# Work moved off the vector engine: input residue split and layer-norm apply go to GpSimd and ScalarE, with the softmax order on VectorE and the split schedule shifted

A Trainium2 kernel in raw Bass, reviewed for correctness before it was run.

## The reference

~~~python
import numpy as np
import jax
import jax.numpy as jnp
def _softmax(x, axis=-1):
    return jax.nn.softmax(x, axis=axis)
def _gelu(x):
    return jax.nn.gelu(x, approximate=True)
def _silu(x):
    return jax.nn.silu(x)
def _sigmoid(x):
    return jax.nn.sigmoid(x)
def _layernorm(x, axis=-1, eps=1e-05):
    m = jnp.mean(x, axis=axis, keepdims=True)
    v = jnp.var(x, axis=axis, keepdims=True)
    return (x - m) / jnp.sqrt(v + eps)
def _scatter_add(tgt, idx, src, axis=0):
    return tgt.at[idx].add(src)
def _segment_sum(src, seg, n):
    return jax.ops.segment_sum(src, seg, n)
kernel_name = 'mk_adj_resnorm_d1_adj_r2_5a28fe'
def setup_inputs(seed: int=0):
    np.random.seed(seed)
    _w = jnp.asarray
    def _rec_inputs():
        import jax
        import jax.numpy as jnp
        _gk = jax.random.key(seed)
        x = 7.22e-05 + 1 * jax.random.normal(jax.random.fold_in(_gk, 1), (128, 128, 512), jnp.float32)
        _a = jax.random.bernoulli(jax.random.fold_in(_gk, 2), 0.125, (128, 128, 128))
        _a = jnp.logical_or(_a, jnp.swapaxes(_a, -1, -2))
        _a = jnp.logical_or(_a, jnp.eye(128, dtype=bool))
        _af = _a.astype(jnp.float32)
        _af = _af * jax.random.uniform(jax.random.fold_in(_gk, 3), (128, 128, 128), jnp.float32, 0.05, 4.42607)
        adj = _af
        return (x, adj)
    x, adj = _rec_inputs()
    def _L0_gnn_setup():
        import jax, jax.numpy as jnp
        import numpy as np
        NUM_HEADS = 16
        key = jax.random.key(seed)
        ks = jax.random.split(key, 7)
        B, N, D = (16, 256, 512)
        return {'x': jax.random.normal(ks[0], (B, N, D), dtype=jnp.float32), 'spatial_encoding': jax.random.normal(ks[1], (B, N, N), dtype=jnp.float32), 'edge_encoding': jax.random.normal(ks[2], (B, N, N), dtype=jnp.float32), 'Wq': jax.random.normal(ks[3], (D, D), dtype=jnp.float32) * D ** (-0.5), 'Wk': jax.random.normal(ks[4], (D, D), dtype=jnp.float32) * D ** (-0.5), 'Wv': jax.random.normal(ks[5], (D, D), dtype=jnp.float32) * D ** (-0.5), 'Wo': jax.random.normal(ks[6], (D, D), dtype=jnp.float32) * D ** (-0.5)}
    _L0_gnn_all = _L0_gnn_setup()
    _L0_gnn_in = {k: v for k, v in _L0_gnn_all.items() if k in ('Wq', 'Wk', 'Wv', 'Wo')}
    del _L0_gnn_all
    return {'x': x, 'adj': adj, 'L0_gnn_Wq': _L0_gnn_in['Wq'], 'L0_gnn_Wk': _L0_gnn_in['Wk'], 'L0_gnn_Wv': _L0_gnn_in['Wv'], 'L0_gnn_Wo': _L0_gnn_in['Wo']}
def reference(x, adj, L0_gnn_Wq, L0_gnn_Wk, L0_gnn_Wv, L0_gnn_Wo):
    import jax
    import jax.numpy as jnp
    def _L0_gnn_ref(x, spatial_encoding, edge_encoding, Wq, Wk, Wv, Wo):
        import jax, jax.numpy as jnp
        import numpy as np
        NUM_HEADS = 16
        B, N, D = x.shape
        H = NUM_HEADS
        hd = D // H
        scale = D ** (-0.5)
        def split_heads(t):
            return t.reshape(B, N, H, hd).transpose(0, 2, 1, 3)
        q = split_heads(x @ Wq.T)
        k = split_heads(x @ Wk.T)
        v = split_heads(x @ Wv.T)
        bias = (spatial_encoding + edge_encoding)[:, None]
        a = jnp.einsum('bhnd,bhmd->bhnm', q, k) * scale + bias
        row_nonzero = jnp.any(a != 0, axis=-1, keepdims=True)
        a = jnp.where(row_nonzero, a, -jnp.inf)
        p = jax.nn.softmax(a, axis=-1)
        p = jnp.where(jnp.isnan(p), 0.0, p)
        o = jnp.einsum('bhnm,bhmd->bhnd', p, v)
        o = o.transpose(0, 2, 1, 3).reshape(B, N, D)
        return o @ Wo.T
    x = _layernorm(x + _L0_gnn_ref(x, adj, adj, L0_gnn_Wq, L0_gnn_Wk, L0_gnn_Wv, L0_gnn_Wo), axis=-1)
    return x
_drawn_inputs = setup_inputs
def setup_inputs(seed=0):
    import zlib
    import numpy as np
    out = dict(_drawn_inputs(seed))
    spreads = {}
    factors = {}
    for name, (base, spread) in spreads.items():
        noise = np.random.default_rng([zlib.crc32(name.encode()), seed]).standard_normal(out[name].shape)
        drawn = base * np.exp(spread * noise) if base else spread * noise
        out[name] = jnp.asarray(drawn.astype(out[name].dtype))
    for name, factor in factors.items():
        out[name] = (out[name] * factor).astype(out[name].dtype)
    return out
~~~

## The kernel before

This version passed the check below.

~~~python
from contextlib import ExitStack
import concourse.bass as bass
from concourse import mybir
F32 = mybir.dt.float32
F32R = mybir.dt.float32r
ALU = mybir.AluOpType
ACT = mybir.ActivationFunctionType
AX = mybir.AxisListType
P = 128
GRAPHS = 128
NODES = 128
D = 512
HEADS = 16
HD = D // HEADS
CH = D // P
TILES = CH
TH = HEADS // TILES
GG = 4
GROUPS = GRAPHS // GG
SPG = TILES * GG
PAIR = 2
STEPS = PAIR * SPG
ITERS = GROUPS // PAIR
SCALE = float(D) ** -0.5
EPS = 1e-5
BIG = 3.0e38
INF = float("inf")
PLAN = [("q", 1, 0), ("v", 0, 1), ("v", 1, 1), ("k", 2, 0),
        ("q", 2, 0), ("o", 0, -1), ("o", 1, -1), ("k", 3, 0),
        ("q", 3, 0), ("o", 2, -1), ("o", 3, -1), ("k", 0, 1),
        ("q", 0, 1), ("v", 2, 1), ("v", 3, 1), ("k", 1, 1)]
FIRST = [("k", 0), ("q", 0), ("v", 0), ("v", 1), ("v", 2), ("v", 3), ("k", 1)]
ORDER = "kqvo"
WEIGHT = {"q": 0, "k": 1, "v": 2, "o": 3}
SPLIT_AT = 11
LN_LAG = 6
DRAIN = 10 + LN_LAG + 1
class Step:
    def __init__(self, m, r):
        self.m, self.r = m, r
        self.r16 = r % SPG
        self.par = (r // SPG) % PAIR
        self.t = self.r16 // GG
        self.i = r % GG
    def times(self, per, const):
        return self.m * per + const
    def _count(self, per, const, most):
        n = self.m * per + const
        if isinstance(self.m, int) and not 0 < n <= most:
            return None
        return n
    def quad(self, lag):
        return self._count(STEPS, self.r - lag + 1, GROUPS * SPG)
    def phase(self, lag):
        return self._count(PAIR * TILES, self.r // GG - lag + 1, GROUPS * TILES)
    def group(self, ahead):
        return self._count(PAIR, self.r // SPG + ahead + 1, GROUPS)
    def product(self, lag):
        r = self.r - lag
        kind, index, ahead = PLAN[r % SPG]
        g = r // SPG + ahead
        n = self._count(PAIR * GG, GG * g + index + 1, GRAPHS)
        return None if n is None else (kind, index, g % PAIR, n)
def o_slot(tile, par):
    return tile if tile or not par else TILES
def build(nc, xt_d, x_d, adj_d, wq_d, wk_d, wv_d, wo_d, out_d):
    ctx = ExitStack()
    with ctx:
        def sb(name, shape, dt=F32):
            return ctx.enter_context(nc.sbuf_tensor(name, shape, dt))
        def bank(name):
            return ctx.enter_context(nc.psum_tensor(name, [P, 512], F32))
        def sem(name):
            return ctx.enter_context(nc.semaphore(name))
        w_hi = sb("w_hi", [P, 4, CH, D], F32R)
        w_lo = sb("w_lo", [P, 4, CH, D], F32R)
        xt_raw = sb("xt_raw", [P, 2, 512])
        xt_hi = sb("xt_hi", [P, PAIR, CH, 512], F32R)
        xt_lo = sb("xt_lo", [P, PAIR, CH, 512], F32R)
        q_hi = sb("q_hi", [P, 2, 512], F32R)
        q_lo = sb("q_lo", [P, 2, 512], F32R)
        k_hi = sb("k_hi", [P, 512], F32R)
        k_lo = sb("k_lo", [P, 512], F32R)
        kd_hi = sb("kd_hi", [P, 2, GG, TH * NODES], F32R)
        kd_lo = sb("kd_lo", [P, 2, GG, TH * NODES], F32R)
        v_sb = sb("v_sb", [P, PAIR, GG, D])
        x_sb = sb("x_sb", [P, GG, D])
        adj_sb = sb("adj_sb", [P, PAIR, GG, NODES])
        neg_a = sb("neg_a", [P, 2, TH, NODES])
        e_sb = sb("e_sb", [P, 2, TH, NODES])
        e_t = sb("e_t", [P, 2, TH, NODES])
        o_hi = sb("o_hi", [P, TILES + 1, 512], F32R)
        o_lo = sb("o_lo", [P, TILES + 1, 512], F32R)
        ident = sb("ident", [P, P])
        constants = sb("constants", [P, 4])
        ones, eps, minus_half, one_and_half = (constants[:, c:c + 1] for c in range(4))
        neg_max = sb("neg_max", [P, 2, TH])
        neg_min = sb("neg_min", [P, 2, TH])
        sums = sb("sums", [P, 2, TH])
        recip = sb("recip", [P, 2, TH])
        abs_max = sb("abs_max", [P, 2, TH])
        nonzero = sb("nonzero", [P, 2, TH])
        r_inv = sb("r_inv", [P, 2, TH])
        ln_stats = sb("ln_stats", [P, 6])
        mean_var = sb("mean_var", [P, GG, 2])
        ln_tmp = sb("ln_tmp", [P, 6])
        rstd = sb("rstd", [P, GG])
        ps_w = [bank("ps_w0"), bank("ps_w1")]
        ps_s = [bank("ps_s0"), bank("ps_s1")]
        ps_t = [bank("ps_t0"), bank("ps_t1")]
        ps_o = [bank("ps_o0"), bank("ps_o1")]
        consts = sem("consts")
        CONSTS = 6
        zeroed = sem("zeroed")
        w_loaded = {(kind, c): sem(f"w{kind}_loaded{c}") for kind in ORDER for c in range(CH)}
        w_hi_done = sem("w_hi_done")
        w_lo_done = sem("w_lo_done")
        xt_staged = {(g, c): sem(f"xt_staged{g}{c}") for g in range(PAIR) for c in range(CH)}
        xt_loaded = [sem(f"xt_loaded{n}") for n in range(2)]
        x_loaded = sem("x_loaded")
        adj_loaded = [sem(f"adj_loaded{n}") for n in range(PAIR)]
        adj_done = sem("adj_done")
        xt_hi_done = sem("xt_hi_done")
        xt_lo_done = sem("xt_lo_done")
        made = {kind: sem(f"{kind}_made") for kind in "qkvo"}
        v_copied = sem("v_copied")
        q_hi_done = sem("q_hi_done")
        q_lo_done = sem("q_lo_done")
        k_hi_done = sem("k_hi_done")
        k_lo_done = sem("k_lo_done")
        kd_done = sem("kd_done")
        scores_done = sem("scores_done")
        biased = sem("biased")
        min_done = sem("min_done")
        exp_done = sem("exp_done")
        turned = sem("turned")
        turned_copied = sem("turned_copied")
        values_done = sem("values_done")
        abs_done = sem("abs_done")
        nonzero_done = sem("nonzero_done")
        recip_done = sem("recip_done")
        r_done = sem("r_done")
        normalised = sem("normalised")
        o_hi_done = sem("o_hi_done")
        o_lo_done = sem("o_lo_done")
        added = sem("added")
        stats_done = sem("stats_done")
        mean_done = sem("mean_done")
        pool_step = sem("pool_step")
        rstd_done = sem("rstd_done")
        normed = sem("normed")
        stored = sem("stored")
        def iterations(eng, step):
            for r in range(STEPS):
                step(Step(0, r))
            with eng.Fori(1, ITERS - 1) as m:
                for r in range(STEPS):
                    step(Step(m, r))
            for r in range(STEPS + DRAIN):
                step(Step(ITERS - 1, r))
        w_stage = {"k": v_sb[:, 1], "q": x_sb[:, :, :], "v": v_sb[:, 0], "o": v_sb[:, 1]}
        xt_stage = {(g, c): buffer[:, c % 2].rearrange("p a b -> p (a b)")
                    for g, c, buffer in ((0, 0, neg_a), (0, 1, neg_a), (0, 2, e_sb), (0, 3, e_sb), (1, 0, e_t), (1, 1, e_t))}
        xt_stage[1, 2] = xt_raw[:, 0, :]
        xt_stage[1, 3] = xt_raw[:, 1, :]
        block = ctx.enter_context(nc.Block())
        @block.sync
        def _(sp):
            def stage_w(kind, c):
                sp.dma_start(w_stage[kind][:, c], {"q": wq_d, "k": wk_d, "v": wv_d, "o": wo_d}[kind][:, c]
                             ).then_inc(w_loaded[kind, c], 16)
            def stage_chunk(g, c):
                sp.dma_start(xt_stage[g, c], xt_d[g, c]).then_inc(xt_staged[g, c], 16)
            for c in range(CH):
                stage_chunk(0, c)
                stage_w("k", c)
            for c in range(CH):
                stage_w("q", c)
            for c in range(CH):
                stage_w("v", c)
            sp.dma_start(adj_sb[:, 0], adj_d[0]).then_inc(adj_loaded[0], 16)
            for c in range(CH):
                stage_chunk(1, c)
            for c in range(CH):
                if c == 0:
                    sp.wait_ge(w_hi_done, CH)
                    sp.wait_ge(w_lo_done, CH)
                stage_w("o", c)
            def step(s):
                g = s.r // SPG
                for c in range(CH):
                    if s.r16 == (0 if c < 2 else SPLIT_AT + c - 1) and (n := s.group(2)) is not None:
                        before = s.times(PAIR * CH, CH * (g + 2) + c - 1)
                        sp.wait_ge(xt_hi_done, before)
                        sp.wait_ge(xt_lo_done, before)
                        sp.dma_start(xt_raw[:, c % 2, :], xt_d[n - 1, c]).then_inc(xt_loaded[c % 2], 16)
                if s.r16 == 0 and (n := s.group(1)) is not None:
                    if (n1 := s.quad(1)) is not None:
                        sp.wait_ge(biased, n1)
                    sp.dma_start(adj_sb[:, 1 - s.par], adj_d[n - 1]).then_inc(adj_loaded[1 - s.par], 16)
                if (p := s.product(LN_LAG)) is not None and p[0] == "o":
                    sp.wait_ge(normed, p[3])
                    sp.dma_start(out_d[s.times(PAIR, (s.r - LN_LAG) // SPG - 1), :, p[1], :],
                                 x_sb[:, p[1], :]).then_inc(stored, 16)
                if s.r16 == 1 and (n := s.group(-1)) is not None:
                    if s.group(-2) is not None:
                        sp.wait_ge(stored, s.times(16 * GG * PAIR, 16 * GG * (g - 1)))
                    sp.dma_start(x_sb[:, :, :], x_d[n - 1]).then_inc(x_loaded, 16)
            sp.wait_ge(w_hi_done, 2 * CH)
            sp.wait_ge(w_lo_done, 2 * CH)
            iterations(sp, step)
            sp.wait_ge(stored, 16 * GRAPHS)
        @block.gpsimd
        def _(pool):
            pool.memset(ident[:, :], 0.0).then_inc(consts, 1)
            pool.memset(ones, 1.0).then_inc(consts, 1)
            pool.memset(eps, EPS).then_inc(consts, 1)
            pool.memset(minus_half, -0.5).then_inc(consts, 1)
            pool.memset(one_and_half, 1.5).then_inc(consts, 1)
            pool.memset(kd_hi[:, :, :, :].bitcast(F32), 0.0).then_inc(zeroed, 1)
            pool.wait_ge(consts, 5)
            pool.affine_select(out=ident[:, :], in_=ident[:, :], compare_op=ALU.not_equal, fill=1.0,
                               base=0, pattern=[[-1, P]], channel_multiplier=1).then_inc(consts, 1)
            def spread(slot):
                for dense, diagonal in ((k_hi, kd_hi), (k_lo, kd_lo)):
                    for h in range(TH):
                        rows = slice(HD * h, HD * (h + 1))
                        out = diagonal[rows, slot, :, h * NODES:(h + 1) * NODES]
                        block = dense[rows, :].bitcast(F32).rearrange("p (g n) -> p g n", g=GG)
                        if dense is k_hi and h == 0:
                            pool.tensor_tensor(out, block, constants[rows, 0:1].unsqueeze(2).to_broadcast([HD, GG, NODES]),
                                               ALU.mult)
                        else:
                            last = pool.tensor_scalar(out, block, 1.0, 0.0, ALU.mult, ALU.add)
                last.then_inc(kd_done, 1)
            pool.wait_ge(zeroed, 2)
            pool.wait_ge(consts, CONSTS)
            pool.wait_ge(k_hi_done, 1)
            pool.wait_ge(k_lo_done, 1)
            spread(0)
            def latest(s, kind, lag):
                for more in range(lag, lag + 2 * SPG):
                    if (p := s.product(more)) is not None and p[0] == kind:
                        return p[3]
            def step(s):
                if (p := s.product(1)) is not None and p[0] == "k":
                    pool.wait_ge(k_hi_done, p[3])
                    pool.wait_ge(k_lo_done, p[3])
                    if (n1 := s.quad(1)) is not None:
                        pool.wait_ge(scores_done, n1)
                    if (n1 := latest(s, "o", 4)) is not None:
                        pool.wait_ge(rstd_done, n1)
                    spread(p[1] % 2)
                if (p := s.product(3)) is not None and p[0] == "o":
                    i = p[1]
                    ve, y, vy, vyy, half, rest = (ln_tmp[:, c:c + 1] for c in range(6))
                    before = GG * ((s.r - 3) // SPG - 1) + i
                    def own(c):
                        pool.wait_ge(pool_step, s.times(6 * PAIR * GG, 6 * before + c))
                    pool.wait_ge(kd_done, latest(s, "k", 1))
                    pool.wait_ge(mean_done, p[3])
                    pool.tensor_tensor(ve, mean_var[:, i, 1:2], eps, ALU.add).then_inc(pool_step, 1)
                    own(1)
                    pool.tensor_tensor(y, ve, minus_half, ALU.pow).then_inc(pool_step, 1)
                    own(2)
                    pool.tensor_tensor(vy, ve, y, ALU.mult).then_inc(pool_step, 1)
                    own(3)
                    pool.tensor_tensor(vyy, vy, y, ALU.mult).then_inc(pool_step, 1)
                    own(4)
                    pool.tensor_tensor(half, vyy, minus_half, ALU.mult).then_inc(pool_step, 1)
                    own(5)
                    pool.tensor_tensor(rest, half, one_and_half, ALU.add).then_inc(pool_step, 1)
                    own(6)
                    pool.tensor_tensor(rstd[:, i:i + 1], y, rest, ALU.mult).then_inc(rstd_done, 1)
            iterations(pool, step)
        @block.tensor
        def _(pe):
            def split_product(out, chunks, lhs_hi, lhs_lo, rhs_hi, rhs_lo, before=None):
                for c in range(chunks):
                    if before:
                        before(c)
                    pe.matmul(out, lhs_lo(c), rhs_hi(c), start=(c == 0), stop=False)
                    pe.matmul(out, lhs_hi(c), rhs_lo(c), start=False, stop=False)
                for c in range(chunks):
                    last = pe.matmul(out, lhs_hi(c), rhs_hi(c), start=False, stop=(c == chunks - 1))
                return last
            def weight_product(kind, index, par, out, before=None):
                w, cols = WEIGHT[kind], slice(index * P, (index + 1) * P)
                if kind in "qk":
                    last = split_product(out, CH, lambda c: w_hi[:, w, c, cols], lambda c: w_lo[:, w, c, cols],
                                         lambda c: xt_hi[:, par, c, :], lambda c: xt_lo[:, par, c, :], before)
                elif kind == "v":
                    last = split_product(out, CH, lambda c: xt_hi[:, par, c, cols], lambda c: xt_lo[:, par, c, cols],
                                         lambda c: w_hi[:, w, c, :], lambda c: w_lo[:, w, c, :], before)
                else:
                    last = split_product(out, CH, lambda c: o_hi[:, o_slot(c, par), cols],
                                         lambda c: o_lo[:, o_slot(c, par), cols],
                                         lambda c: w_hi[:, w, c, :], lambda c: w_lo[:, w, c, :], before)
                last.then_inc(made[kind], 1)
            released = {"v": v_copied, "k": k_lo_done, "q": q_lo_done, "o": added}
            for u, (kind, index) in enumerate(FIRST):
                def before(c):
                    n = CH * ORDER.index(kind) + c + 1
                    if kind == "k":
                        pe.wait_ge(xt_hi_done, c + 1)
                        pe.wait_ge(xt_lo_done, c + 1)
                    pe.wait_ge(w_hi_done, n)
                    pe.wait_ge(w_lo_done, n)
                if u >= 2:
                    k2, i2 = FIRST[u - 2]
                    pe.wait_ge(released[k2], i2 + 1)
                weight_product(kind, index, 0, ps_w[(u + 1) % 2][:, :], before if index == 0 else None)
            pe.wait_ge(consts, CONSTS)
            def step(s):
                b = s.r % 2
                if s.quad(0) is not None:
                    if s.i == 0:
                        pe.wait_ge(kd_done, s.phase(0))
                        pe.wait_ge(q_lo_done, s.phase(0))
                    if (n := s.quad(2)) is not None:
                        pe.wait_ge(biased, n)
                    slot, nodes = s.t % 2, slice(s.i * NODES, (s.i + 1) * NODES)
                    split_product(ps_s[b][:, :], 1, lambda c: q_hi[:, slot, nodes], lambda c: q_lo[:, slot, nodes],
                                  lambda c: kd_hi[:, slot, s.i, :], lambda c: kd_lo[:, slot, s.i, :]
                                  ).then_inc(scores_done, 1)
                if (n := s.quad(2)) is not None:
                    if (n4 := s.quad(4)) is not None:
                        pe.wait_ge(turned_copied, n4)
                    pe.wait_ge(normalised, n)
                    for h in range(TH):
                        last = pe.transpose(ps_t[b][:, h * P:(h + 1) * P], e_sb[:, b, h, :], ident[:, :])
                    last.then_inc(turned, 1)
                if (p := s.product(0)) is not None:
                    kind, index, par, n = p
                    for lag in range(2, SPG, 2):
                        if (p2 := s.product(lag)) is not None:
                            pe.wait_ge(released[p2[0]], p2[3])
                            break
                    if kind == "v" and index == 0:
                        pe.wait_ge(xt_hi_done, s.times(PAIR * CH, CH * (s.r // SPG + 2)))
                        pe.wait_ge(xt_lo_done, s.times(PAIR * CH, CH * (s.r // SPG + 2)))
                    if kind == "o" and index == 0:
                        if not isinstance(s.m, int) or s.m == 0:
                            pe.wait_ge(w_hi_done, 4 * CH)
                            pe.wait_ge(w_lo_done, 4 * CH)
                        pe.wait_ge(o_hi_done, s.times(PAIR * TILES, TILES * (s.r // SPG)))
                        pe.wait_ge(o_lo_done, s.times(PAIR * TILES, TILES * (s.r // SPG)))
                    weight_product(kind, index, par, ps_w[b][:, :])
                if (n := s.quad(2)) is not None:
                    r2 = s.r - 2
                    par, t, i = (r2 // SPG) % PAIR, (r2 % SPG) // GG, r2 % GG
                    if r2 % SPG < GG:
                        pe.wait_ge(v_copied, s.times(PAIR * GG, GG * (r2 // SPG) + i + 1))
                    if i == 0 and (n1 := s.phase(2)) is not None:
                        pe.wait_ge(o_lo_done, n1)
                    pe.wait_ge(turned_copied, n)
                    for h in range(TH):
                        cols = slice((TH * t + h) * HD, (TH * t + h + 1) * HD)
                        last = pe.matmul(ps_o[(r2 // GG) % 2][HD * h:HD * (h + 1), i * P:(i + 1) * P], v_sb[:, par, i, cols],
                                         e_t[:, b, h, :], start=True, stop=True)
                    last.then_inc(values_done, 1)
            iterations(pe, step)
        @block.scalar
        def _(act):
            def copy(out, in_, scale=1.0):
                return act.activation(out, in_, ACT.Copy, scale=scale)
            def take(kind, index, par, n, in_, later):
                act.wait_ge(made[kind], n)
                if kind == "v":
                    copy(v_sb[:, par, index, :], in_).then_inc(v_copied, 1)
                elif kind == "q":
                    copy(q_hi[:, index % 2, :], in_, SCALE).then_inc(q_hi_done, 1)
                elif kind == "k":
                    if later:
                        act.wait_ge(kd_done, n - 1)
                    copy(k_hi[:, :], in_).then_inc(k_hi_done, 1)
            def weight_hi(kind, c):
                act.wait_ge(w_loaded[kind, c], 16)
                copy(w_hi[:, WEIGHT[kind], c, :], w_stage[kind][:, c]).then_inc(w_hi_done, 1)
            def staged_hi(g, c):
                act.wait_ge(xt_staged[g, c], 16)
                copy(xt_hi[:, g, c, :], xt_stage[g, c]).then_inc(xt_hi_done, 1)
            def first(u):
                kind, index = FIRST[u]
                take(kind, index, 0, index + 1, ps_w[(u + 1) % 2][:, :], False)
            for c in range(CH):
                staged_hi(0, c)
                weight_hi("k", c)
            for c in range(CH):
                weight_hi("q", c)
            first(0)
            for c in range(CH):
                weight_hi("v", c)
            first(1)
            first(2)
            for c in range(CH):
                staged_hi(1, c)
            first(3)
            for c in range(CH):
                weight_hi("o", c)
            first(4)
            first(5)
            def step(s):
                b = s.r % 2
                if (p := s.product(1)) is not None and p[0] != "o":
                    kind, index, par, n = p
                    if isinstance(s.m, int) and s.m == 0 and (kind, par, index) == ("v", 1, 0):
                        act.wait_ge(w_lo_done, 4 * CH)
                    take(kind, index, par, n, ps_w[1 - b][:, :], True)
                if (n := s.quad(2)) is not None:
                    if (n4 := s.quad(4)) is not None:
                        act.wait_ge(values_done, n4)
                    act.wait_ge(turned, n)
                    copy(e_t[:, b].rearrange("p a b -> p (a b)"), ps_t[b][:, :]).then_inc(turned_copied, 1)
                if (n := s.quad(0)) is not None:
                    if (n2 := s.quad(2)) is not None:
                        act.wait_ge(turned, n2)
                    act.wait_ge(biased, n)
                    for h in range(TH):
                        last = act.activation(e_sb[:, b, h, :], neg_a[:, b, h, :], ACT.Exp, scale=-1.0,
                                              bias=neg_max[:, b, h:h + 1],
                                              accum_out=sums[:, b, h:h + 1])
                    last.then_inc(exp_done, 1)
                c = s.r16 - SPLIT_AT
                if 0 <= c < CH and s.group(2) is not None:
                    g = s.r // SPG
                    if c == 0:
                        act.wait_ge(made["q"], s.times(PAIR * TILES, TILES * (g + 1)))
                    act.wait_ge(xt_loaded[c % 2], s.times(16 * PAIR * 2, 16 * (2 * g + c // 2 + 1)))
                    copy(xt_hi[:, s.par, c, :], xt_raw[:, c % 2, :]).then_inc(xt_hi_done, 1)
                if s.i == 2 and (n := s.phase(1)) is not None:
                    f = s.r // GG - 1
                    g, t = f // TILES, f % TILES
                    free = s._count(PAIR * GG, GG * (g if t else g - 1), GRAPHS)
                    if free is not None:
                        act.wait_ge(made["o"], free)
                    act.wait_ge(values_done, s.quad(3))
                    copy(o_hi[:, o_slot(t, g % PAIR), :], ps_o[f % 2][:, :]).then_inc(o_hi_done, 1)
            iterations(act, step)
        @block.vector
        def _(dve):
            def rest(out, whole, hi):
                return dve.tensor_tensor(out, whole, hi.bitcast(F32), ALU.subtract)
            def x_lo(par, c, n, whole):
                dve.wait_ge(xt_hi_done, n)
                rest(xt_lo[:, par, c, :], whole, xt_hi[:, par, c, :]).then_inc(xt_lo_done, 1)
            def double_adj(par):
                adj = adj_sb[:, par].rearrange("p a b -> p (a b)")
                dve.tensor_scalar(adj, adj, 2.0, None, ALU.mult).then_inc(adj_done, 1)
            def take_lo(kind, index, n, in_, later):
                if kind == "q":
                    dve.wait_ge(q_hi_done, n)
                    dve.scalar_tensor_tensor(out=q_lo[:, index % 2, :], in0=in_, scalar=SCALE,
                                             in1=q_hi[:, index % 2, :].bitcast(F32), op0=ALU.mult,
                                             op1=ALU.subtract).then_inc(q_lo_done, 1)
                elif kind == "k":
                    if later:
                        dve.wait_ge(kd_done, n - 1)
                    dve.wait_ge(k_hi_done, n)
                    rest(k_lo[:, :], in_, k_hi[:, :]).then_inc(k_lo_done, 1)
            def weight_lo(kind, c):
                dve.wait_ge(w_hi_done, CH * ORDER.index(kind) + c + 1)
                w = WEIGHT[kind]
                rest(w_lo[:, w, c, :], w_stage[kind][:, c], w_hi[:, w, c, :]).then_inc(w_lo_done, 1)
            dve.memset(kd_lo[:, :, :, :].bitcast(F32), 0.0).then_inc(zeroed, 1)
            for c in range(CH):
                x_lo(0, c, c + 1, xt_stage[0, c])
                weight_lo("k", c)
            for c in range(CH):
                weight_lo("q", c)
            take_lo("k", 0, 1, ps_w[1][:, :], False)
            for c in range(CH):
                weight_lo("v", c)
            take_lo("q", 0, 1, ps_w[0][:, :], False)
            for c in range(CH):
                x_lo(1, c, CH + c + 1, xt_stage[1, c])
            for c in range(CH):
                weight_lo("o", c)
            dve.wait_ge(adj_loaded[0], 16)
            double_adj(0)
            def step(s):
                b = s.r % 2
                g = s.r // SPG
                c = s.r16 - SPLIT_AT - 1
                if 0 <= c < CH and s.group(2) is not None:
                    x_lo(s.par, c, s.times(PAIR * CH, CH * (g + 2) + c + 1), xt_raw[:, c % 2, :])
                if s.i == 3 and (n := s.phase(1)) is not None:
                    f = s.r // GG - 1
                    slot = o_slot(f % TILES, (f // TILES) % PAIR)
                    dve.wait_ge(o_hi_done, n)
                    rest(o_lo[:, slot, :], ps_o[f % 2][:, :], o_hi[:, slot, :]).then_inc(o_lo_done, 1)
                if (n := s.quad(0)) is not None:
                    dve.wait_ge(scores_done, n)
                    if s.r16 == 0:
                        dve.wait_ge(adj_done, s.group(0))
                    if (n2 := s.quad(2)) is not None:
                        dve.wait_ge(exp_done, n2)
                aggr = (p := s.product(3)) is not None and p[0] == "o"
                if aggr:
                    dve.wait_ge(stats_done, p[3])
                a = 1 - b
                if (n := s.quad(1)) is not None:
                    if (n3 := s.quad(3)) is not None:
                        dve.wait_ge(abs_done, n3)
                    dve.wait_ge(biased, n)
                    dve.tensor_reduce(neg_min[:, a], neg_a[:, a], AX.X, ALU.max).then_inc(min_done, 1)
                    if (n3 := s.quad(3)) is not None:
                        dve.wait_ge(r_done, n3)
                    dve.wait_ge(exp_done, n)
                    dve.reciprocal(recip[:, a], sums[:, a]).then_inc(recip_done, 1)
                    if (n3 := s.quad(3)) is not None:
                        dve.wait_ge(nonzero_done, n3)
                    dve.wait_ge(min_done, n)
                    dve.scalar_tensor_tensor(out=abs_max[:, a], in0=neg_max[:, a], scalar=-1.0, in1=neg_min[:, a],
                                             op0=ALU.mult, op1=ALU.max).then_inc(abs_done, 1)
                if aggr:
                    dve.bn_aggr(mean_var[:, p[1], :], ln_stats[:, :]).then_inc(mean_done, 1)
                def bias(h):
                    return dve.tensor_tensor_reduce(
                        out=neg_a[:, b, h, :], in0=ps_s[b][:, h * NODES:(h + 1) * NODES],
                        in1=adj_sb[:, s.par, s.i, :], scale=-1.0, scalar=INF, op0=ALU.add, op1=ALU.min,
                        accum_out=neg_max[:, b, h:h + 1])
                if s.quad(0) is not None:
                    bias(0)
                    bias(1)
                if (n := s.quad(1)) is not None:
                    dve.wait_ge(abs_done, n)
                    dve.tensor_scalar(nonzero[:, a], abs_max[:, a], 0.0, None, ALU.is_gt).then_inc(nonzero_done, 1)
                if s.quad(0) is not None:
                    bias(2)
                    bias(3).then_inc(biased, 1)
                if (n := s.quad(1)) is not None:
                    if (n3 := s.quad(3)) is not None:
                        dve.wait_ge(normalised, n3)
                    dve.wait_ge(nonzero_done, n)
                    dve.wait_ge(recip_done, n)
                    dve.scalar_tensor_tensor(out=r_inv[:, a], in0=recip[:, a], scalar=0.0, in1=nonzero[:, a],
                                             op0=ALU.max, op1=ALU.mult).then_inc(r_done, 1)
                    dve.wait_ge(r_done, n)
                    dve.scalar_tensor_tensor(out=e_sb[:, a], in0=e_sb[:, a], scalar=BIG,
                                             in1=r_inv[:, a].unsqueeze(2).to_broadcast([P, TH, NODES]),
                                             op0=ALU.min, op1=ALU.mult).then_inc(normalised, 1)
                if (p := s.product(1)) is not None:
                    kind, index, par, n = p
                    if kind == "o":
                        if index == 0:
                            dve.wait_ge(x_loaded, s.times(16 * PAIR, 16 * ((s.r - 1) // SPG)))
                        dve.wait_ge(made["o"], n)
                        row = x_sb[:, index, :]
                        dve.tensor_tensor(row, ps_w[1 - b][:, :], row, ALU.add).then_inc(added, 1)
                    else:
                        take_lo(kind, index, n, ps_w[1 - b][:, :], True)
                if (p := s.product(2)) is not None and p[0] == "o":
                    n = p[3]
                    dve.wait_ge(added, n)
                    if not (isinstance(n, int) and n == 1):
                        dve.wait_ge(mean_done, n - 1)
                    dve.bn_stats(ln_stats[:, :], x_sb[:, p[1], :]).then_inc(stats_done, 1)
                if (p := s.product(LN_LAG)) is not None and p[0] == "o":
                    dve.wait_ge(rstd_done, p[3])
                    row = x_sb[:, p[1], :]
                    dve.tensor_scalar(row, row, mean_var[:, p[1], 0:1], rstd[:, p[1]:p[1] + 1], ALU.subtract,
                                      ALU.mult).then_inc(normed, 1)
                if s.r16 == SPLIT_AT and s.group(1) is not None:
                    dve.wait_ge(adj_loaded[1 - s.par], s.times(16, 16 * (s.par + 1)))
                    double_adj(1 - s.par)
            iterations(dve, step)
def kernel(x, adj, L0_gnn_Wq, L0_gnn_Wk, L0_gnn_Wv, L0_gnn_Wo):
    import numpy as np
    import concourse.bacc as bacc
    from concourse.bass_utils import run_bass_kernel_spmd
    x, adj = np.asarray(x), np.asarray(adj)
    def turned(w):
        return np.ascontiguousarray(np.asarray(w).T.reshape(CH, P, D).transpose(1, 0, 2))
    xg = x.reshape(GROUPS, GG, NODES, D)
    arrays = {
        "xt": np.ascontiguousarray(xg.reshape(GROUPS, GG * NODES, CH, P).transpose(0, 2, 3, 1)),
        "x": np.ascontiguousarray(xg.transpose(0, 2, 1, 3)),
        "adj": np.ascontiguousarray(adj.reshape(GROUPS, GG, NODES, NODES).transpose(0, 2, 1, 3)),
        "wq": turned(L0_gnn_Wq),
        "wk": turned(L0_gnn_Wk),
        "wv": turned(L0_gnn_Wv),
        "wo": turned(L0_gnn_Wo),
    }
    nc = bacc.Bacc("TRN2", target_bir_lowering=False, num_devices=1)
    aps = [nc.dram_tensor(name, a.shape, F32, kind="ExternalInput").ap() for name, a in arrays.items()]
    out = nc.dram_tensor("out", [GROUPS, NODES, GG, D], F32, kind="ExternalOutput").ap()
    build(nc, *aps, out)
    r = run_bass_kernel_spmd(nc, [arrays], core_ids=[0])
    got = r.results[0]["out"]
    return np.ascontiguousarray(got.transpose(0, 2, 1, 3)).reshape(GRAPHS, NODES, D)
~~~

## The change

The change relieves VectorE, the busiest engine. GpSimd now computes the low part of the transposed input (`xt_lo`), and ScalarE applies the layer norm as `Identity(rstd * x + shift)`. GpSimd prepares `shift = -mean * rstd` in a longer scalar chain. The input split starts two steps earlier (`SPLIT_AT = 9`). VectorE's short dependent softmax operations are interleaved with the four `bias` operations so that its self-waits are covered by useful work.

~~~diff
--- before.py
+++ after.py
@@ -31,9 +31,9 @@
         ("q", 0, 1), ("v", 2, 1), ("v", 3, 1), ("k", 1, 1)]
 FIRST = [("k", 0), ("q", 0), ("v", 0), ("v", 1), ("v", 2), ("v", 3), ("k", 1)]
 ORDER = "kqvo"
 WEIGHT = {"q": 0, "k": 1, "v": 2, "o": 3}
-SPLIT_AT = 11
+SPLIT_AT = 9
 LN_LAG = 6
 DRAIN = 10 + LN_LAG + 1
 class Step:
     def __init__(self, m, r):
@@ -91,10 +91,10 @@
         e_t = sb("e_t", [P, 2, TH, NODES])
         o_hi = sb("o_hi", [P, TILES + 1, 512], F32R)
         o_lo = sb("o_lo", [P, TILES + 1, 512], F32R)
         ident = sb("ident", [P, P])
-        constants = sb("constants", [P, 4])
-        ones, eps, minus_half, one_and_half = (constants[:, c:c + 1] for c in range(4))
+        constants = sb("constants", [P, 5])
+        ones, eps, minus_half, one_and_half, minus_one = (constants[:, c:c + 1] for c in range(5))
         neg_max = sb("neg_max", [P, 2, TH])
         neg_min = sb("neg_min", [P, 2, TH])
         sums = sb("sums", [P, 2, TH])
         recip = sb("recip", [P, 2, TH])
@@ -102,16 +102,17 @@
         nonzero = sb("nonzero", [P, 2, TH])
         r_inv = sb("r_inv", [P, 2, TH])
         ln_stats = sb("ln_stats", [P, 6])
         mean_var = sb("mean_var", [P, GG, 2])
-        ln_tmp = sb("ln_tmp", [P, 6])
+        ln_tmp = sb("ln_tmp", [P, 7])
         rstd = sb("rstd", [P, GG])
+        shift = sb("shift", [P, GG])
         ps_w = [bank("ps_w0"), bank("ps_w1")]
         ps_s = [bank("ps_s0"), bank("ps_s1")]
         ps_t = [bank("ps_t0"), bank("ps_t1")]
         ps_o = [bank("ps_o0"), bank("ps_o1")]
         consts = sem("consts")
-        CONSTS = 6
+        CONSTS = 7
         zeroed = sem("zeroed")
         w_loaded = {(kind, c): sem(f"w{kind}_loaded{c}") for kind in ORDER for c in range(CH)}
         w_hi_done = sem("w_hi_done")
         w_lo_done = sem("w_lo_done")
@@ -216,10 +217,11 @@
             pool.memset(ones, 1.0).then_inc(consts, 1)
             pool.memset(eps, EPS).then_inc(consts, 1)
             pool.memset(minus_half, -0.5).then_inc(consts, 1)
             pool.memset(one_and_half, 1.5).then_inc(consts, 1)
+            pool.memset(minus_one, -1.0).then_inc(consts, 1)
             pool.memset(kd_hi[:, :, :, :].bitcast(F32), 0.0).then_inc(zeroed, 1)
-            pool.wait_ge(consts, 5)
+            pool.wait_ge(consts, 6)
             pool.affine_select(out=ident[:, :], in_=ident[:, :], compare_op=ALU.not_equal, fill=1.0,
                                base=0, pattern=[[-1, P]], channel_multiplier=1).then_inc(consts, 1)
             def spread(slot):
                 for dense, diagonal in ((k_hi, kd_hi), (k_lo, kd_lo)):
@@ -242,37 +244,52 @@
                 for more in range(lag, lag + 2 * SPG):
                     if (p := s.product(more)) is not None and p[0] == kind:
                         return p[3]
             def step(s):
+                g = s.r // SPG
+                def min_count(const):
+                    n = s.times(PAIR * CH, const)
+                    return min(n, CH * GROUPS) if isinstance(n, int) else n
+                c = s.r16 - SPLIT_AT - 1
+                if 0 <= c < CH and s.group(2) is not None:
+                    n = s.times(PAIR * CH, CH * (g + 2) + c + 1)
+                    pool.wait_ge(kd_done, latest(s, "k", 2))
+                    pool.wait_ge(xt_hi_done, n)
+                    pool.tensor_tensor(xt_lo[:, s.par, c, :], xt_raw[:, c % 2, :],
+                                       xt_hi[:, s.par, c, :].bitcast(F32), ALU.subtract).then_inc(xt_lo_done, 1)
                 if (p := s.product(1)) is not None and p[0] == "k":
                     pool.wait_ge(k_hi_done, p[3])
                     pool.wait_ge(k_lo_done, p[3])
                     if (n1 := s.quad(1)) is not None:
                         pool.wait_ge(scores_done, n1)
+                    pool.wait_ge(xt_lo_done, min_count(CH * (g + 2) + (3 if s.r16 == 12 else 0)))
                     if (n1 := latest(s, "o", 4)) is not None:
                         pool.wait_ge(rstd_done, n1)
                     spread(p[1] % 2)
                 if (p := s.product(3)) is not None and p[0] == "o":
                     i = p[1]
-                    ve, y, vy, vyy, half, rest = (ln_tmp[:, c:c + 1] for c in range(6))
+                    ve, minus_mean, y, vy, vyy, half, rest = (ln_tmp[:, c:c + 1] for c in range(7))
                     before = GG * ((s.r - 3) // SPG - 1) + i
                     def own(c):
-                        pool.wait_ge(pool_step, s.times(6 * PAIR * GG, 6 * before + c))
+                        pool.wait_ge(pool_step, s.times(8 * PAIR * GG, 8 * before + c))
                     pool.wait_ge(kd_done, latest(s, "k", 1))
                     pool.wait_ge(mean_done, p[3])
                     pool.tensor_tensor(ve, mean_var[:, i, 1:2], eps, ALU.add).then_inc(pool_step, 1)
+                    pool.tensor_tensor(minus_mean, mean_var[:, i, 0:1], minus_one, ALU.mult).then_inc(pool_step, 1)
                     own(1)
                     pool.tensor_tensor(y, ve, minus_half, ALU.pow).then_inc(pool_step, 1)
-                    own(2)
+                    own(3)
                     pool.tensor_tensor(vy, ve, y, ALU.mult).then_inc(pool_step, 1)
-                    own(3)
+                    own(4)
                     pool.tensor_tensor(vyy, vy, y, ALU.mult).then_inc(pool_step, 1)
-                    own(4)
+                    own(5)
                     pool.tensor_tensor(half, vyy, minus_half, ALU.mult).then_inc(pool_step, 1)
-                    own(5)
+                    own(6)
                     pool.tensor_tensor(rest, half, one_and_half, ALU.add).then_inc(pool_step, 1)
-                    own(6)
-                    pool.tensor_tensor(rstd[:, i:i + 1], y, rest, ALU.mult).then_inc(rstd_done, 1)
+                    own(7)
+                    pool.tensor_tensor(rstd[:, i:i + 1], y, rest, ALU.mult).then_inc(pool_step, 1)
+                    own(8)
+                    pool.tensor_tensor(shift[:, i:i + 1], minus_mean, rstd[:, i:i + 1], ALU.mult).then_inc(rstd_done, 1)
             iterations(pool, step)
         @block.tensor
         def _(pe):
             def split_product(out, chunks, lhs_hi, lhs_lo, rhs_hi, rhs_lo, before=None):
@@ -435,8 +452,13 @@
                     if free is not None:
                         act.wait_ge(made["o"], free)
                     act.wait_ge(values_done, s.quad(3))
                     copy(o_hi[:, o_slot(t, g % PAIR), :], ps_o[f % 2][:, :]).then_inc(o_hi_done, 1)
+                if (p := s.product(LN_LAG)) is not None and p[0] == "o":
+                    act.wait_ge(rstd_done, p[3])
+                    row = x_sb[:, p[1], :]
+                    act.activation(row, row, ACT.Identity, scale=rstd[:, p[1]:p[1] + 1],
+                                   bias=shift[:, p[1]:p[1] + 1]).then_inc(normed, 1)
             iterations(act, step)
         @block.vector
         def _(dve):
             def rest(out, whole, hi):
@@ -480,11 +502,8 @@
             double_adj(0)
             def step(s):
                 b = s.r % 2
                 g = s.r // SPG
-                c = s.r16 - SPLIT_AT - 1
-                if 0 <= c < CH and s.group(2) is not None:
-                    x_lo(s.par, c, s.times(PAIR * CH, CH * (g + 2) + c + 1), xt_raw[:, c % 2, :])
                 if s.i == 3 and (n := s.phase(1)) is not None:
                     f = s.r // GG - 1
                     slot = o_slot(f % TILES, (f // TILES) % PAIR)
                     dve.wait_ge(o_hi_done, n)
@@ -498,45 +517,50 @@
                 aggr = (p := s.product(3)) is not None and p[0] == "o"
                 if aggr:
                     dve.wait_ge(stats_done, p[3])
                 a = 1 - b
-                if (n := s.quad(1)) is not None:
-                    if (n3 := s.quad(3)) is not None:
-                        dve.wait_ge(abs_done, n3)
-                    dve.wait_ge(biased, n)
-                    dve.tensor_reduce(neg_min[:, a], neg_a[:, a], AX.X, ALU.max).then_inc(min_done, 1)
-                    if (n3 := s.quad(3)) is not None:
-                        dve.wait_ge(r_done, n3)
-                    dve.wait_ge(exp_done, n)
-                    dve.reciprocal(recip[:, a], sums[:, a]).then_inc(recip_done, 1)
-                    if (n3 := s.quad(3)) is not None:
-                        dve.wait_ge(nonzero_done, n3)
-                    dve.wait_ge(min_done, n)
-                    dve.scalar_tensor_tensor(out=abs_max[:, a], in0=neg_max[:, a], scalar=-1.0, in1=neg_min[:, a],
-                                             op0=ALU.mult, op1=ALU.max).then_inc(abs_done, 1)
-                if aggr:
-                    dve.bn_aggr(mean_var[:, p[1], :], ln_stats[:, :]).then_inc(mean_done, 1)
                 def bias(h):
                     return dve.tensor_tensor_reduce(
                         out=neg_a[:, b, h, :], in0=ps_s[b][:, h * NODES:(h + 1) * NODES],
                         in1=adj_sb[:, s.par, s.i, :], scale=-1.0, scalar=INF, op0=ALU.add, op1=ALU.min,
                         accum_out=neg_max[:, b, h:h + 1])
+                if (n := s.quad(1)) is not None:
+                    n3 = s.quad(3)
+                    if n3 is not None:
+                        dve.wait_ge(abs_done, n3)
+                    dve.wait_ge(biased, n)
+                    dve.tensor_reduce(neg_min[:, a], neg_a[:, a], AX.X, ALU.max).then_inc(min_done, 1)
+                    if n3 is not None:
+                        dve.wait_ge(r_done, n3)
+                    dve.wait_ge(exp_done, n)
+                    dve.reciprocal(recip[:, a], sums[:, a]).then_inc(recip_done, 1)
                 if s.quad(0) is not None:
                     bias(0)
+                if aggr:
+                    dve.bn_aggr(mean_var[:, p[1], :], ln_stats[:, :]).then_inc(mean_done, 1)
+                if (n := s.quad(1)) is not None:
+                    if n3 is not None:
+                        dve.wait_ge(nonzero_done, n3)
+                    dve.wait_ge(min_done, n)
+                    dve.scalar_tensor_tensor(out=abs_max[:, a], in0=neg_max[:, a], scalar=-1.0, in1=neg_min[:, a],
+                                             op0=ALU.mult, op1=ALU.max).then_inc(abs_done, 1)
+                if s.quad(0) is not None:
                     bias(1)
                 if (n := s.quad(1)) is not None:
                     dve.wait_ge(abs_done, n)
                     dve.tensor_scalar(nonzero[:, a], abs_max[:, a], 0.0, None, ALU.is_gt).then_inc(nonzero_done, 1)
                 if s.quad(0) is not None:
                     bias(2)
-                    bias(3).then_inc(biased, 1)
                 if (n := s.quad(1)) is not None:
-                    if (n3 := s.quad(3)) is not None:
+                    if n3 is not None:
                         dve.wait_ge(normalised, n3)
                     dve.wait_ge(nonzero_done, n)
                     dve.wait_ge(recip_done, n)
                     dve.scalar_tensor_tensor(out=r_inv[:, a], in0=recip[:, a], scalar=0.0, in1=nonzero[:, a],
                                              op0=ALU.max, op1=ALU.mult).then_inc(r_done, 1)
+                if s.quad(0) is not None:
+                    bias(3).then_inc(biased, 1)
+                if (n := s.quad(1)) is not None:
                     dve.wait_ge(r_done, n)
                     dve.scalar_tensor_tensor(out=e_sb[:, a], in0=e_sb[:, a], scalar=BIG,
                                              in1=r_inv[:, a].unsqueeze(2).to_broadcast([P, TH, NODES]),
                                              op0=ALU.min, op1=ALU.mult).then_inc(normalised, 1)
@@ -555,13 +579,8 @@
                     dve.wait_ge(added, n)
                     if not (isinstance(n, int) and n == 1):
                         dve.wait_ge(mean_done, n - 1)
                     dve.bn_stats(ln_stats[:, :], x_sb[:, p[1], :]).then_inc(stats_done, 1)
-                if (p := s.product(LN_LAG)) is not None and p[0] == "o":
-                    dve.wait_ge(rstd_done, p[3])
-                    row = x_sb[:, p[1], :]
-                    dve.tensor_scalar(row, row, mean_var[:, p[1], 0:1], rstd[:, p[1]:p[1] + 1], ALU.subtract,
-                                      ALU.mult).then_inc(normed, 1)
                 if s.r16 == SPLIT_AT and s.group(1) is not None:
                     dve.wait_ge(adj_loaded[1 - s.par], s.times(16, 16 * (s.par + 1)))
                     double_adj(1 - s.par)
             iterations(dve, step)
~~~

## The check

The check is the build for the chip, then a run in the instruction-level simulator with its race detector on. The run must end, and the outputs must be finite and agree with the reference within bounds. The ways it can end:

A. it passes
B. a data race: two accesses to the same memory (SBUF, PSUM or DRAM) that nothing orders, a PSUM bank conflict among them
C. a semaphore race: a wait that different increments can meet, or an increment or clear that is not ordered with a wait and can change what the wait sees
D. deadlock or hang: instructions wait on each other for ever, whether the build finds the cycle, the simulator stops, or the run times out
E. NaN or inf turns up in an output or on the way
F. wrong values: finite, but they differ from the reference by more than the check allows
G. a read of memory that was never written or still holds another tile's data, or an access out of bounds
H. the build refuses the kernel: no space, an operand or instruction that the hardware rules do not allow, or a check of the builder such as low-precision accumulation
I. the chip stops the program with an error

## The review, before the run

**Input split at step 9.** The last products that read `xt_hi[par]` of group G are `("k", 3, 0)` at step 7 and `("q", 3, 0)` at step 8. ScalarE waits `made["q"]` at 4(G+1) before chunk 0, which covers both. Later products of the group use the other parity. The sync engine reloads `xt_raw` at steps 10 and 11, after `xt_hi_done` and `xt_lo_done` reach 4(G+2)+1 and +2. GpSimd makes the `xt_lo_done` ones at steps 10 and 11. No cycle.

**`xt_lo_done` has two producers.** VectorE gives the first 8. GpSimd waits for 8 in its first `k` block, so its own increments follow. The spread waits 4(G+2), or +3 at step 12, matching chunks 0 to 2 at steps 10 to 12. From G=30 `min_count` caps it at 128, the true total. In the symbolic loop G is at most 29, so it asks for at most 127.

**Constants.** There are six memsets, a wait for 6, then `affine_select` makes 7. This agrees with `CONSTS`.

**VectorE reorder.** `bias(0)` overwrites `neg_a[b]` and `neg_max[b]` of quad r-2. The `min_done` and `abs_done` waits of step r-1 cover VectorE's readers, and `exp_done` covers ScalarE. `biased` is still on `bias(3)`. `n3` is set whenever it is used.

**Layer norm on ScalarE.** `rstd_done` follows `mean_done`, which follows `stats_done` and `added`, so the row is ready. VectorE no longer waits on `rstd_done`. Reuse of `mean_var`, `rstd` and `shift` is still ordered by `normed`, `stored`, the reload of `x_sb`, `x_loaded`, then `bn_aggr`. The drain reaches r=48, exactly the last row's lag. The algebra is right.

**The GpSimd scalar chain.** There are eight `pool_step` increments per row, and the base is `8 * before`. `own(1)`, `own(3)` to `own(8)` each cover the read-after-write that follows.

Reuse of `ln_tmp` by the next row is the doubtful part. The last operation, `shift[:, i:i + 1], minus_mean, rstd[...]`, reads `minus_mean` and signals only `rstd_done`. The next row issues `ve`, then writes `minus_mean`, both before its `own(1)`.

Row 0 runs at GpSimd step 8 and row 1 at step 9. Between them GpSimd waits only for these:
- `kd_done` for k3, whose spread came before row 0's chain.
- `mean_done` for row 1. VectorE reaches it without any dependence on row 0's `rstd_done`. ScalarE first waits on that at step 11.

Nothing therefore says that row 0's `shift` has finished reading when row 1 overwrites `minus_mean`. Rows 2 and 3 at steps 12 and 13 have the same gap. The `xt_lo` operation at step 13 waits on k0's spread and on `xt_hi_done`, neither of which follows row 2's `shift`. Between rows 1 and 2, and across groups, the spread's `rstd_done` wait closes it wherever that spread runs.

The old chain did not have this hole. `ve` had readers that were already waited for. `y` and `rest`, read by the old last operation, were rewritten only after `own(1)`, whose increment came from a later instruction.

Program order on one engine is evidently not trusted here. The passing version has VectorE wait on its own `mean_done, n - 1` before rewriting `ln_stats`, and on its own `normalised, n3` before rewriting `r_inv`. Both are pure write-after-read guards. A detector that wants them should report `minus_mean`. If it excuses same-engine write-after-read, nothing else found would fail.

**Other points.** The extra SBUF is a few dozen bytes on about 204.5 KiB. float32r outputs from GpSimd already occur in `spread`. Scale and bias as [P,1] operands are legal per the Trainium skill's "ScalarE: Activation LUTs". PSUM ownership is unchanged.

The place that deserves the least trust is the reuse of `minus_mean` between consecutive rows.

A 0.30, B 0.60, C 0.03, D 0.03, E 0.005, F 0.01, G 0.005, H 0.015, I 0.005
Forecast: B

## The result

The version failed with a data race.

~~~text
RaceCondition: Single-core race (core 0)
WRITE(ln_tmp) without proper synchronization with prior op READ(ln_tmp) which is Pool instruction #90, but this WRITE is only synchronized with Pool instructions through #89.
Prior Instruction I-468 :  PL TensorTensor wait:S[pool_step]>=8 out=[dt.float32@shift_set:[[4, 128], [1, 1]]] in=[dt.float32@ln_tmp_set+1:[[7, 128], [1, 1]], dt.float32@rstd_set:[[4, 128], [1, 1]]] op=AluOpType.mult  update:S[rstd_done]++1
Current Instruction I-472 :  PL TensorTensor out=[dt.float32@ln_tmp_set+1:[[7, 128], [1, 1]]] in=[dt.float32@mean_var_set+2:[[8, 128], [1, 1]], dt.float32@constants_set+4:[[5, 128], [1, 1]]] op=AluOpType.mult  update:S[pool_step]++1
~~~

## The repair

A later version passed the same check. Against the failing version:

~~~diff
--- before.py
+++ after.py
@@ -272,6 +272,8 @@
                     def own(c):
                         pool.wait_ge(pool_step, s.times(8 * PAIR * GG, 8 * before + c))
                     pool.wait_ge(kd_done, latest(s, "k", 1))
+                    if not (isinstance(p[3], int) and p[3] == 1):
+                        pool.wait_ge(rstd_done, p[3] - 1)
                     pool.wait_ge(mean_done, p[3])
                     pool.tensor_tensor(ve, mean_var[:, i, 1:2], eps, ALU.add).then_inc(pool_step, 1)
                     pool.tensor_tensor(minus_mean, mean_var[:, i, 0:1], minus_one, ALU.mult).then_inc(pool_step, 1)
~~~

## Why

**The fault.** The new chain writes `minus_mean` near the top of each row:

`pool.tensor_tensor(minus_mean, mean_var[:, i, 0:1], minus_one, ALU.mult).then_inc(pool_step, 1)`

It reads it in the last operation:

`pool.tensor_tensor(shift[:, i:i + 1], minus_mean, rstd[:, i:i + 1], ALU.mult).then_inc(rstd_done, 1)`

`ln_tmp` has a single copy, so every row uses the same seven columns. The last read is counted only in `rstd_done`. The next row's write stands before `own(1)`, and the waits above it are only `kd_done` and `mean_done`.

**How the message comes about.** The prior instruction waits for `S[pool_step]>=8`. The code asks there for `8 * before + 8` plus `8 * PAIR * GG` for each trip `s.m`, so `before` is 0 and the peeled first trip is running. This is the first row's `shift` operation, reading column 1 of `ln_tmp`.

That row runs where `s.product(3)` is `("o", 0, -1)` with a valid count, at r = 24. The second row follows at r = 25. At r = 25 GpSimd has no `xt_lo` operation (c = -1) and no spread (`product(1)` is a `q`), so the second row's chain follows the first row's directly.

Before that write, the strongest wait on GpSimd's own recent work was the first row's `own(8)`. It proves the `rstd` operation finished, which fits Pool instruction #89. The `shift` operation is #90, and nothing up to the write covers it. `kd_done` counts a spread issued before the first row's chain, and `mean_done` comes from VectorE, which does not wait for that `shift`.

The write of `ve` just before is not at fault: its old readers were covered by the first row's own waits.

By the same reading, the third and fourth rows of a group (steps 12 and 13) have the gap. Between the second and third rows, and between groups, a spread's `rstd_done` wait closes it wherever that spread runs. The tool reported only the first case.

**The repair.** It adds two lines ahead of `ve`: a condition that skips the very first row, and

`pool.wait_ge(rstd_done, p[3] - 1)`

`rstd_done` rises once per row, on the `shift` operation. `p[3]` is the row's count from 1, so `p[3] - 1` means every earlier row has finished its last read of `ln_tmp`. For the second row it waits for 1. The awaited increment is always from an earlier GpSimd instruction, so it cannot form a cycle. This gives a real order and is not just a way to silence the check. Every other changed line stays as it was, and the repaired version passed, so none of them needed a correction for this check.

**Not settled.** "Through #89" suggests that the detector counts progress along the engine, so moving the `minus_mean` write below `own(1)` might also satisfy it: `own(1)` waits on the later `ve` operation. Not run.

## On a chip

Harm is unlikely but not excluded: the read and the write touch the same partitions, and the Trainium skill's "GPSIMD Engine Reference" says that each core starts its share of the next instruction after finishing its own share of the last, warning of stale reads across different cores' partitions. That page does not speak of a write after a read within one core, and no chip run is shown.

## The review in hindsight

The forecast was right, and the review named the buffer, both instructions and the pair of rows that the tool reported. The deciding step was to take the last reader of each `ln_tmp` column and ask which semaphore carries its completion: the `shift` operation "reads `minus_mean` and signals only `rstd_done`", while the next row writes it "before its `own(1)`". It then checked each wait between the two rows and found that none followed the read.

It also explained why the old chain was clean, by comparing where `y` and `rest` were rewritten. The chance of 0.30 for a pass rested on doubt whether the detector asks for order between a read and a later write on one engine. The guards it cited from the passing version, such as the wait on `mean_done, n - 1`, pointed the right way, and the run settled it.

## What to carry to other kernels

When a chain of operations over one scratch buffer gains a new first write or a new last read, check the seam between consecutive trips. For each column, find its last reader, the semaphore which that reader increments, and, before the next trip's first write, a wait for that reader's count or for the count of a later compute operation of the same engine, directly or through a chain of other engines' waits, or an explicit drain. Waits inside a trip that prove each value was produced do not by themselves prove that the last reader of every column has finished, and the race detector here asks for that proof even when both instructions are on GpSimd.
